# A change to a kernel

A Trainium2 kernel in raw Bass. Each change is traced through the code before it is run; then its result is given, and at the end why.

## The inputs

The reference program's inputs, by name, type and shape:

~~~text
L0_attn_x: float32 [8, 512, 256]
L0_attn_Wq: float32 [256, 256]
L0_attn_Wk: float32 [256, 256]
L0_attn_Wv: float32 [256, 256]
L0_attn_Wb: float32 [256, 4]
L0_attn_conv_q: float32 [256, 1, 4]
L0_attn_conv_k: float32 [256, 1, 4]
L0_attn_conv_v: float32 [256, 1, 4]
L0_attn_g: float32 [64]
L0_attn_Wo: float32 [256, 256]
L0_ffn_centroids: float32 [8, 256]
L0_ffn_ln_g: float32 [8, 256]
L0_ffn_ln_b: float32 [8, 256]
L0_ffn_w1: float32 [8, 256, 1024]
L0_ffn_b1: float32 [8, 1024]
L0_ffn_w2: float32 [8, 1024, 256]
L0_ffn_b2: float32 [8, 256]
~~~

## The kernel

This version passes the check below. Parts that the changes do not touch are left out, as marked.

~~~python
import concourse.bass as bass
from concourse import mybir
from contextlib import ExitStack
P = 128
D = 256
B, L = 8, 512
T = B * L
NT = T // P
TB = L // P
NH, HD = 4, 64
C = 64
NC = L // C
KS = 4
E, F = 8, 1024
FC = F // P
NBLK = NT + E - 1
EPS = 1e-5
LEVELS = [2, 4, 8, 16, 32]
# ... lines 19 to 32 stand in the diff
PRM = {}
_at = 0
for _n, _w in (("taps", 6 * KS), ("ln_g", E * 2), ("ln_b", E * 2), ("b1", E * FC), ("g", 1), ("cw", 2 * (E + NH))):
# ... lines 36 to 38 left out
def block_kernel(nc, x, con, ids, prm, wqkv, wo, w1, w2, b2, out):
# ... lines 40 to 42 left out
    with ctx:
        def sb(name, shape, dt=fp32):
            return ctx.enter_context(nc.sbuf_tensor(name, shape, dt))
        def sem(name):
            return ctx.enter_context(nc.semaphore(name))
# ... lines 48 to 53 left out
        def w1_of(slot, k, h):
            return W[:, bass.ds(slot * WE + (k * F + h * 512), 512)]
        def w2_of(slot, c):
            return W[:, bass.ds(slot * WE + (2 * F + c * D), D)]
        XX = sb("XX", [P, NT, D])
        CO = sb("CO", [P, CON_W])
        PR = sb("PR", [P, PRM_W])
        IDS = sb("IDS", [P, NT + NBLK], i32)
# ... lines 62 to 64 left out
        def con_(name, lo=0, n=None):
            a, w = CON[name]
            return CO[:, a + lo:a + lo + (w if n is None else n)]
        def prm_(name, lo=0, n=None):
# ... lines 69 to 80 stand in the diff
        BETA = sb("BETA", [P, NT, NH])
        SLOT = sb("SLOT", [P, NT], i32)
        EB = sb("EB", [P, 2, NBLK], i32)
        CUMB = sb("CUMB", [P, E], i32)
        IDX = sb("IDX", [P, NBLK], i32)
        XT = sb("XT", [P, 2, L])
        QKV = sb("QKV", [P, 6, L])
        KK = sb("KK", [P, TB, 3 * D])
        KTT = sb("KTT", [P, 4, L])
        RAW = [sb(f"RAW{i}", [P, KS - 1 + L]) for i in range(2)]
        SQ = sb("SQ", [P, 2, L])
        YS = sb("YS", [P, 2, L])
        RK = sb("RK", [P, TB, NH])
        CF = sb("CF", [P, TB, 2, NH])
        LL = sb("LL", [P, 2, L])
# ... lines 96 to 107 left out
        XN = [KKf[:, h * TB * D:(h + 1) * TB * D].rearrange("p (t d) -> p t d", d=D) for h in range(2)]
        XN2 = [KKf[:, 2 * TB * D:3 * TB * D].rearrange("p (t d) -> p t d", d=D),
               KTT[:, 0:2, :].rearrange("p c t -> p (c t)").rearrange("p (t d) -> p t d", d=D)]
        XTA = [KTT[:, 2:4, :], LL[:, :, :]]
        XG = sb("XG", [P, D])
        XGT = sb("XGT", [P, 2, P])
        H = sb("H", [P, 2, 512])
# ... lines 115 to 117 left out
        YT = [H[:, :, :].rearrange("p a b -> p (a b)").rearrange("p (t d) -> p t d", d=D),
# ... lines 119 to 123 left out
        PS = [ctx.enter_context(nc.psum_tensor(f"PS{i}", [P, 512], fp32)) for i in range(8)]
        s_ld_con = sem("ld_con")
        s_ld_x = [sem(f"ld_x{i}") for i in range(B)]
        s_ld_prm = sem("ld_prm")
        s_ld_ids = sem("ld_ids")
        s_x_ready = sem("x_ready")
# ... lines 130 to 132 left out
        s_xn2_ready = sem("xn2_ready")
        s_wait_carrier = sem("wait_carrier")
        s_xn2_stored = [sem(f"xn2_stored{i}") for i in range(2)]
        s_xt_ready = sem("xt_ready")
        s_xt_stored = [sem(f"xt_stored{i}") for i in range(2)]
# ... lines 138 to 146 left out
        s_yt_in = [sem(f"yt_in{i}") for i in range(2)]
        s_summed = sem("summed")
# ... lines 149 to 151 left out
        s_xn_ready = sem("xn_ready")
        s_xx_ready = sem("xx_ready")
        s_slots_ready = sem("slots_ready")
        s_rows_in = sem("rows_in")
# ... lines 156 to 174 stand in the diff
        s_y_ps = sem("y_ps")
        s_ht_dve = sem("ht_dve")
# ... lines 177 to 184 left out
        s_t1_done = sem("t1_done")
# ... lines 186 to 209 left out
        s_ysq_ready = sem("ysq_ready")
        s_qsq_ready = sem("qsq_ready")
# ... lines 212 to 223 stand in the diff
        s_xt_in = sem("xt_in")
        s_ksq_ready = sem("ksq_ready")
# ... lines 226 to 240 left out
            v = XY[:, half, tile * P:(tile + 1) * P].rearrange("p (n c) -> p n c", c=2 * s)
            return v[:, :, half * s:half * s + s]
# ... lines 243 to 253 stand in the diff
            for g in range(B):
                sp.dma_start(XX[:, g * TB:(g + 1) * TB, :],
                             x[g * L:(g + 1) * L, :].rearrange(rows, p=P)).then_inc(s_ld_x[g], 16)
# ... lines 257 to 259 left out
            for g in range(B):
                sp.wait_ge(s_ld_x[g], 16)
                sp.sem_inc(s_x_ready, 1)
            sp.wait_ge(s_ld_ids, 16)
            sp.dma_start(slot_token.rearrange("(p j) a -> p (j a)", p=P), IDS[:, NT:NT + NBLK]
# ... lines 265 to 267 left out
            def store_norms(i, h):
                sp.wait_ge(s_xn2_ready, 2 * i + h + 1)
                sp.sem_inc(s_wait_carrier, 1)
                sp.dma_start(ffn_rows[bass.ds((2 * i + h) * L, L), :].rearrange(rows, p=P),
                             XN2[h]).then_inc(s_xn2_stored[h], 16)
                sp.wait_ge(s_xt_ready, 2 * i + h + 1)
                sp.sem_inc(s_wait_carrier, 1)
                for k in range(2):
                    sp.dma_start(xn_cols[k, :, bass.ds((2 * i + h) * L, L)], XTA[h][:, k, :]
                                 ).then_inc(s_xt_stored[h], 16)
# ... lines 278 to 290 left out
            sp.wait_ge(s_slot_scattered, 16 * NT)
            sp.dma_start(IDX[:, :], slot_token.rearrange("(j p) a -> p (j a)", p=P),
                         allow_slow_non_contiguous=True).then_inc(s_idx_loaded, 16)
            for e in range(RING):
                sp.wait_ge(s_ld_w[e], 32)
                sp.sem_inc(s_w_ready, 1)
            sp.wait_ge(s_eblk_ready, 1)
            for e in range(RING, E):
                done = sp.value_load(CUMB[0:1, e - RING:e - RING + 1], min_val=0, max_val=NBLK)
                sp.wait_ge(s_finished, done + 1)
                sp.sem_inc(s_wait_carrier, 1)
                load_w(e)
                sp.wait_ge(s_ld_w[e], 32)
                sp.sem_inc(s_w_ready, 1)
            sp.wait_ge(s_y_out, 16 * NBLK)
            def fetch(g):
                if g >= 2:
                    sp.wait_ge(s_out_stored[g % 2], 16 * (g // 2))
                sp.dma_start(YT[g % 2], expert_rows[g * L:(g + 1) * L, :].rearrange(rows, p=P)
                             ).then_inc(s_yt_in[g % 2], 16)
            fetch(0)
            fetch(1)
            for g in range(B):
                sp.wait_ge(s_summed, g + 1)
                sp.dma_start(out[g * L:(g + 1) * L, :].rearrange(rows, p=P), YT[g % 2]
                             ).then_inc(s_out_stored[g % 2], 16)
                if g + 2 < B:
                    fetch(g + 2)
            for h in range(2):
                sp.wait_ge(s_out_stored[h], 16 * (B // 2))
        @block.gpsimd
        def _(pool):
# ... lines 323 to 325 left out
            pool.memset(SD[:, :, 0:1], 0.0).then_inc(s_sd_zero, 1)
            pool.memset(XG[:, :], 0.0).then_inc(s_xg_zero, 1)
# ... lines 328 to 333 stand in the diff
                for h in range(2):
                    residual(i, h)
            pool.wait_ge(s_slots_ready, 1)
            pool.wait_ge(s_slot_filled, 16)
            for t in range(NT):
                pool.indirect_dma_start(out=slot_token,
                                        out_offset=bass.IndirectOffsetOnAxis(ap=SLOT[:, t:t + 1], axis=0),
                                        in_=IDS[:, t:t + 1], in_offset=None).then_inc(s_slot_scattered, 16)
            def rows_of(j):
                pool.wait_ge(s_rows_in, 16 * j)
                pool.sem_inc(s_wait_carrier, 1)
                pool.tensor_copy(CUR[0][:, :], IDX[:, bass.ds(j, 1)]).then_inc(s_idx_cur[0], 1)
                pool.wait_ge(s_idx_cur[0], j + 1)
                pool.sem_inc(s_wait_carrier, 1)
                pool.wait_ge(s_xgt_ps, j)
                pool.sem_inc(s_wait_carrier, 1)
# ... lines 350 to 352 left out
            def put(j):
                pool.wait_ge(s_y_out, 16 * j)
                pool.sem_inc(s_wait_carrier, 1)
                pool.tensor_copy(CUR[1][:, :], IDX[:, bass.ds(j, 1)]).then_inc(s_idx_cur[1], 1)
                pool.wait_ge(s_idx_cur[1], j + 1)
                pool.sem_inc(s_wait_carrier, 1)
                pool.wait_ge(s_finished, j + 2)
                pool.sem_inc(s_wait_carrier, 1)
# ... lines 361 to 366 left out
            for h in range(2):
                pool.wait_ge(s_xn2_stored[h], 16 * (B // 2))
# ... lines 369 to 373 left out
            with pool.Fori(2, NBLK - 2) as j:
                rows_of(j + 2)
                put(j - 1)
            for j in range(NBLK - 2, NBLK + 1):
                put(j - 1)
            pool.wait_ge(s_y_out, 16 * NBLK)
        @block.vector
        def _(dve):
            n_chain = [0]
            def chain(ins):
                n_chain[0] += 1
                ins.then_inc(s_route_chain, 1)
# ... lines 386 to 445 stand in the diff
            te = [r.rearrange("p (t e) -> p t e", e=E) for r in RT]
            et = [r.rearrange("p (e t) -> p e t", e=E) for r in RT]
            dve.tensor_reduce(MX[:, :], aff, AX, ALU.max).then_inc(s_route_a, 1)
            dve.wait_ge(s_route_a, 1)
            chain(dve.tensor_tensor(te[0], aff, MX[:, :].unsqueeze(2).to_broadcast([P, NT, E]), ALU.is_ge))
            rank8 = con_("rank8").unsqueeze(1).to_broadcast([P, NT, E])
            chain(dve.tensor_tensor(te[1], te[0], rank8, ALU.mult))
            chain(dve.tensor_reduce(SCR[:, 0, :], te[1], AX, ALU.max))
            dve.tensor_tensor(te[2], rank8, SCR[:, 0, :].unsqueeze(2).to_broadcast([P, NT, E]), ALU.is_equal
                              ).then_inc(s_route_a, 1)
            dve.wait_ge(s_gate_exp, 2)
            chain(dve.tensor_scalar(ALPHA[:, :], ALPHA[:, :], 1.0, None, ALU.add))
            dve.reciprocal(ALPHA[:, :], ALPHA[:, :]).then_inc(s_gates_ready, 1)
            chain(dve.tensor_scalar(BETA[:, :, :], BETA[:, :, :], 1.0, None, ALU.add))
# ... lines 460 to 477 left out
            jb = RB[:, 0:NBLK * E].rearrange("p (j e) -> p j e", e=E)
            eb, e3, e6 = (RB[:, 512 + i * 64:512 + i * 64 + NBLK] for i in range(3))
            dve.tensor_copy(CUMB[:, :], RSM[:, 1, :]).then_inc(s_eblk_ready, 1)
            chain(dve.tensor_tensor(jb, con_("block_ids").rearrange("p (j e) -> p j e", e=E),
                                    RSM[:, 1, :].unsqueeze(1).to_broadcast([P, NBLK, E]), ALU.is_ge))
            chain(dve.tensor_reduce(eb, jb, AX, ALU.add))
            chain(dve.tensor_scalar(eb, eb, float(E - 1), None, ALU.min))
            dve.tensor_copy(EB[:, 0, :], eb).then_inc(s_eblk_ready, 1)
            chain(dve.tensor_scalar(e3, eb, float(RING), float(-RING), ALU.is_ge, ALU.mult))
            chain(dve.tensor_scalar(e6, eb, float(2 * RING), float(-RING), ALU.is_ge, ALU.mult))
            chain(dve.tensor_tensor(e3, e3, e6, ALU.add))
            dve.tensor_tensor(EB[:, 1, :], eb, e3, ALU.add).then_inc(s_eblk_ready, 1)
            dve.wait_ge(s_ld_prm, 16)
            dve.wait_ge(s_ld_wo, 16)
# ... lines 492 to 497 stand in the diff
                e = expert(j)
                dve.wait_ge(s_xgt_ps, j + 1)
                dve.wait_ge(s_h_ps, 2 * j)
                for k in range(2):
                    ins = dve.tensor_scalar(XGT[:, k, :], PS[6][:, k * P:(k + 1) * P],
                                            PR[:, bass.ds(e * 2 + (PRM["ln_g"][0] + k), 1)],
                                            PR[:, bass.ds(e * 2 + (PRM["ln_b"][0] + k), 1)], ALU.mult, ALU.add)
                ins.then_inc(s_xgt_ready, 1)
            def relu(j):
                e = expert(j)
                dve.wait_ge(s_ht_ps, 2 * j + 2)
                dve.wait_ge(s_y_ps, j)
                for c in range(4, FC):
                    ins = dve.tensor_scalar(HT[:, c, :], PS[6][:, (c - 4) * P:(c - 3) * P],
                                            PR[:, bass.ds(e * FC + (PRM["b1"][0] + c), 1)], 0.0, ALU.add, ALU.max)
                ins.then_inc(s_ht_dve, 1)
            def finish(j):
                e = expert(j)
                dve.wait_ge(s_y_ps, j + 1)
                dve.wait_ge(s_y_out, 16 * j)
# ... lines 518 to 531 stand in the diff
                else:
                    dve.wait_ge(s_conv, (6 * f + m) * (KS - 1) + j)
                v = QKV[:, m, :]
                dve.scalar_tensor_tensor(v, RAW[m % 2][:, j:j + L], prm_("taps", m * KS + j, 1), v,
                                         ALU.mult, ALU.add).then_inc(s_conv, 1)
            def back(b, more):
                f = b + 1
                first = isinstance(b, int) and b == 0
# ... lines 540 to 544 left out
                for h in range(2):
                    ins = dve.tensor_tensor(Q8[0][:, h], q8[h], q8[h], ALU.mult)
                ins.then_inc(s_q8_sq, 1)
                dve.wait_ge(s_k_rn, b + 1)
                if first:
                    dve.wait_ge(s_gates_ready, 2)
                beta = BETA[:, bass.ds(b * TB, TB), :]
                dve.tensor_tensor(CF[:, :, 1, :], CF[:, :, 0, :], beta, ALU.mult).then_inc(s_coef, 1)
# ... lines 553 to 558 stand in the diff
                        ps = PS[(1, 3)[t % 2]]
                        kk = KK[:, t, 0:2 * D].rearrange("p (a h d) -> p a h d", a=2, h=NH)
                        for a in range(2):
                            dve.tensor_tensor(kk[:, a], ps[:, 0:D].rearrange("p (h d) -> p h d", h=NH),
                                              CF[:, t, a, :].unsqueeze(2).to_broadcast([P, NH, HD]), ALU.mult)
                        dve.tensor_tensor(KK[:, t, 2 * D:3 * D].rearrange("p (h d) -> p h d", h=NH),
                                          ps[:, D:2 * D].rearrange("p (h d) -> p h d", h=NH),
                                          BETA[:, bass.ds(b * TB + t, 1), :].rearrange("p a h -> p (a h)")
                                          .unsqueeze(2).to_broadcast([P, NH, HD]), ALU.mult
                                          ).then_inc(s_t1_read, 1)
                    for _ in range(4):
                        part(todo)
                dve.wait_ge(s_kwu_ready, 4 * b)
                for u in range(2):
                    dve.wait_ge(s_a_done, 2 * b + u + 1)
                    dve.tensor_tensor(
# ... lines 575 to 577 left out
                        .to_broadcast([P, 2, 2, P]), ALU.mult).then_inc(s_ll_half, 1)
# ... lines 579 to 583 left out
                dve.tensor_tensor(XY[:, :, :].rearrange("p x (t c) -> p x t c", c=P),
                                  LL[:, :, :].rearrange("p x (t c) -> p x t c", c=P),
                                  con_("first_merge").rearrange("p (x c) -> p x c", x=2).unsqueeze(2)
                                  .to_broadcast([P, 2, TB, P]), ALU.mult).then_inc(s_xy_init, 1)
# ... lines 588 to 596 left out
                for l, s in enumerate(LEVELS):
                    dve.wait_ge(s_lv1_done, NL * b + l + 1)
                    dve.tensor_tensor(WV[:, :, :].rearrange("p x (t c) -> p x t c", t=TB),
                                      PS[2][:, :].rearrange("p (x t c) -> p x t c", x=2, t=TB),
                                      con_("merge", l * P, P).rearrange("p (x c) -> p x c", x=2).unsqueeze(2)
                                      .to_broadcast([P, 2, TB, P // 2]), ALU.mult).then_inc(s_lv1_read, 1)
# ... lines 603 to 619 left out
                dve.scalar_tensor_tensor(TT.rearrange("p (t c) -> p t c", c=P),
                                         XY[:, 1, :].rearrange("p (t c) -> p t c", c=P), 3.0,
                                         con_("minus_2i").unsqueeze(1).to_broadcast([P, TB, P]),
                                         ALU.mult, ALU.add).then_inc(s_tt_ready, 1)
                part(todo)
                for t in range(TB):
# ... lines 626 to 639 left out
                    dve.tensor_reduce(KWU[:, :, 2 * t:2 * t + 2], pp.rearrange("p c (n k) -> p c n k", n=2),
                                      AX, ALU.add).then_inc(s_kwu_ready, 1)
# ... lines 642 to 660 left out
                dve.tensor_tensor(Q8[5][:, :, :, :], WU8[:, 0:2], sd8, ALU.mult).then_inc(s_u8_b, 1)
# ... lines 662 to 678 left out
                dve.tensor_tensor(YS[:, :, :], YS[:, :, :], SQ[:, :, :], ALU.add).then_inc(s_ys_ready, 1)
# ... lines 680 to 684 left out
                for h in range(2):
                    dve.wait_ge(s_yn_r, 2 * b + h + 1)
                    dve.tensor_tensor(Y2[:, h, :], Y2[:, h, :], YS[:, h, :], ALU.mult).then_inc(s_o_ready, 1)
                if more:
                    for j in range(KS - 1):
# ... lines 690 to 712 stand in the diff
                    tap(0, m, j)
# ... lines 714 to 716 left out
            with dve.Fori(1, B - 2) as b:
# ... lines 718 to 789 stand in the diff
            act.activation(BETA[:, :, :], AB[:, :, E:E + NH], ACT.Exp, scale=-1.0).then_inc(s_gate_exp, 1)
            def hidden(j, h):
                act.wait_ge(s_h_ps, 2 * j + h + 1)
                if not (isinstance(j, int) and j == 0):
                    act.wait_ge(s_ht_ps, 2 * j + h - 1)
                act.activation(H[:, h, :], PS[4 + h][:, :], ACT.Copy).then_inc(s_h_act, 1)
            def relu(j):
                e = act.value_load(EB[0:1, 0, bass.ds(j, 1)], min_val=0, max_val=E - 1)
                act.wait_ge(s_ht_ps, 2 * j + 1)
                act.wait_ge(s_y_ps, j)
                for c in range(4):
                    ins = act.activation(HT[:, c, :], PS[6][:, c * P:(c + 1) * P], ACT.Relu,
# ... lines 802 to 815 stand in the diff
                    act.dma_start(XT[:, k, :], xn_cols[k, :, bass.ds(f * L, L)]).then_inc(s_xt_in, 16)
            def project(f, m):
                n = 6 * f + m
                act.wait_ge(s_proj_done, n + 1)
                if not (isinstance(f, int) and f == 0 and m < 2):
# ... lines 821 to 827 left out
                act.activation(RAW[m % 2][:, KS - 1:KS - 1 + L], PS[0][:, :], ACT.Copy)
                act.activation(QKV[:, m, :], PS[0][:, :], ACT.Copy, scale=prm_("taps", m * KS + KS - 1, 1)
# ... lines 830 to 840 left out
            def back(b, more):
# ... lines 842 to 850 left out
                act.activation(CF[:, :, 0, :], RK[:, :, :], ACT.Exp, scale=-0.5).then_inc(s_k_rn, 1)
# ... lines 852 to 854 left out
                act.activation(Q8[0][:, :, :, :], PS[3][:, 0:128].rearrange("p (h n c) -> p h n c", h=2, n=NC),
                               ACT.Ln).then_inc(s_q8_ln, 1)
                act.wait_ge(s_q8_ln, b + 1)
                act.activation(Q8[2][:, :, :, :], Q8[0][:, :, :, :], ACT.Exp, scale=-0.5).then_inc(s_q8_r, 1)
                act.activation(Q8[3][:, :, :, :], Q8[0][:, :, :, :], ACT.Exp, scale=0.5).then_inc(s_q8_n, 1)
                act.wait_ge(s_silu_q, b + 1)
                act.activation(SQ[:, :, :], QKV[:, 4:6, :], ACT.Square, scale=EPS ** 0.5).then_inc(s_qsq_ready, 1)
# ... lines 862 to 898 left out
                act.activation(YS[:, :, :], Y2[:, :, :], ACT.Square, scale=HD ** -0.5).then_inc(s_ysq_ready, 1)
# ... lines 900 to 904 left out
                for h in range(2):
                    act.wait_ge(s_yn_done, 2 * b + h + 1)
                    act.activation(YS[:, h, :], PS[2 + h][:, :], ACT.Ln).then_inc(s_yn_ln, 1)
                    act.wait_ge(s_yn_ln, 2 * b + h + 1)
                    act.activation(YS[:, h, :], YS[:, h, :], ACT.Exp, scale=-0.5).then_inc(s_yn_r, 1)
                if more:
                    project(f, 5)
                    if not (isinstance(b, int) and b == B - 2):
# ... lines 913 to 915 left out
                if more:
# ... lines 917 to 924 stand in the diff
            for h in range(2):
                act.wait_ge(s_xt_stored[h], 32 * (B // 2))
# ... lines 927 to 935 left out
            with act.Fori(1, B - 2) as b:
                back(b, True)
            back(B - 2, True)
            back(B - 1, False)
        @block.tensor
# ... lines 941 to 981 stand in the diff
                    pe.wait_ge(s_ht_dve, j - 1)
                for k in range(2):
                    ins = pe.transpose(PS[6][:, k * P:(k + 1) * P], XG[:, k * P:(k + 1) * P], ident)
                ins.then_inc(s_xgt_ps, 1)
            def slot_of(j):
                return pe.value_load(EB[0:1, 1, bass.ds(j, 1)], min_val=0, max_val=RING - 1)
            def up(j, h):
                slot = slot_of(j)
                if h == 0:
                    e = pe.value_load(EB[0:1, 0, bass.ds(j, 1)], min_val=0, max_val=E - 1)
                    pe.wait_ge(s_w_ready, e + 1)
                    pe.wait_ge(s_xgt_ready, j + 1)
                if not (isinstance(j, int) and j == 0):
                    pe.wait_ge(s_h_act, 2 * j + h - 1)
                for k in range(2):
                    ins = pe.matmul(PS[4 + h][:, :], XGT[:, k, :], w1_of(slot, k, h), start=(k == 0), stop=(k == 1))
                ins.then_inc(s_h_ps, 1)
            def turn(j, u):
                pe.wait_ge(s_h_act, 2 * j + u + 1)
                if u == 0:
                    pe.wait_ge(s_xgt_ready, j + 2 if is_block(j + 1) else j + 1)
                else:
                    pe.wait_ge(s_ht_act, j + 1)
                for c in range(4):
                    ins = pe.transpose(PS[6][:, c * P:(c + 1) * P], H[:, u, c * P:(c + 1) * P], ident)
                ins.then_inc(s_ht_ps, 1)
            def down(j, u):
                slot = slot_of(j)
                if u == 0:
                    pe.wait_ge(s_ht_act, j + 1)
                    pe.wait_ge(s_finished, j + 1)
                else:
                    pe.wait_ge(s_ht_dve, j + 1)
                for c in range(4 * u, 4 * u + 4):
                    ins = pe.matmul(PS[7][:, 0:D], HT[:, c, :], w2_of(slot, c), start=(c == 0), stop=(c == FC - 1))
# ... lines 1017 to 1035 stand in the diff
                    if m == 0:
                        pe.wait_ge(s_xt_in, 32 * f + 32)
# ... lines 1038 to 1041 left out
            def back(b, more):
                f = b + 1
                first = isinstance(b, int) and b == 0
# ... lines 1045 to 1054 left out
                pe.wait_ge(s_base_ready, 2 * b)
# ... lines 1056 to 1142 left out
                for h in range(2):
                    pe.matmul(PS[2 + h][:, :], con_("head_ones"), YS[:, h, :], start=True, stop=True
# ... lines 1145 to 1151 left out
                for u in range(2):
# ... lines 1153 to 1155 left out
                                            Y2[:, h, t * P:(t + 1) * P], WOG[:, h, :],
                                            start=(h == 0), stop=(h == 1))
# ... lines 1158 to 1165 stand in the diff
            pe.matmul(PS[7][:, 0:256], ones, RT[2], start=True, stop=True).then_inc(s_counts, 1)
            pe.wait_ge(s_ld_wqkv, 16)
# ... lines 1168 to 1173 left out
            with pe.Fori(1, B - 2) as b:
                back(b, True)
            back(B - 2, True)
            back(B - 1, False)
def constants():
    import numpy as np
    p = np.arange(P)[:, None]
    q = np.arange(P)[None, :]
    same_head = (p // HD == q // HD).astype(np.float32)
    lower = ((p // C == q // C) & (p > q)).astype(np.float32)
    parts = {
        "ident": np.eye(P), "ones": np.ones((P, P)), "head_ones": same_head,
        "head_cols": (p // HD == np.arange(2)[None, :]),
        "neg_strict": np.concatenate([-lower, -lower.T], 1),
        "minus_2i": -2.0 * np.eye(P),
        "tril_rows": np.tile((np.arange(CORR)[None, :] <= np.arange(B)[:, None]).reshape(1, -1), (P, 1)),
        "earlier": (p < q),
        "rank8": np.tile(E - np.arange(E), (P, 1)),
# ... lines 1192 to 1198 stand in the diff
    merge = []
    for s in LEVELS:
        n = np.arange(P // 2)[None, :]
        blk, c = n // s, n % s
        col, tcol = blk * 2 * s + c, blk * 2 * s + s + c
        merge.append((p == col) | ((p // (2 * s) == blk) & (p % (2 * s) >= s)))
        merge.append((p == tcol) | ((p // (2 * s) == blk) & (p % (2 * s) < s)))
    parts["merge"] = np.concatenate(merge, 1)
    out = np.zeros((P, CON_W), np.float32)
    for name, (at, w) in CON.items():
        out[:, at:at + w] = parts[name]
    ids = np.concatenate([P * np.arange(NT)[None, :] + p, np.full((P, NBLK), T)], 1).astype(np.int32)
    return out, ids
def kernel(L0_attn_x, L0_attn_Wq, L0_attn_Wk, L0_attn_Wv, L0_attn_Wb, L0_attn_conv_q, L0_attn_conv_k,
# ... lines 1213 to 1223 left out
    prm = np.concatenate([taps, by_part(L0_ffn_ln_g, 2), by_part(L0_ffn_ln_b, 2), by_part(L0_ffn_b1, FC),
                          np.tile(np.asarray(L0_attn_g), 2).reshape(P, 1),
# ... lines 1226 to 1238 left out
~~~

## The check

Each version is built for the chip and then run in the instruction-level simulator with its race detector on. The run must end, and the outputs must be finite and agree with the reference within bounds. A version can fail by a data race, a semaphore race, a deadlock, NaN or inf, wrong values, a read of memory that it has not written, or a refusal by the build. The simulator fills memory that was never written with NaN and refuses most reads of bytes that still belong to an earlier tile.

## Change 1, to the kernel above

~~~diff
--- before.py
+++ after.py
@@ -19,14 +19,15 @@
 NL = len(LEVELS)
 CORR = B
 RING = 3
-SETS = 7
+SETS = 6
+SLOTS = 33
 CON = {}
 _at = 0
 for _n, _w in (("ident", P), ("ones", P), ("head_ones", P),
                ("head_cols", 2), ("neg_strict", 2 * P), ("first_merge", 2 * P),
                ("merge", NL * P), ("minus_2i", P), ("tril_rows", B * CORR), ("earlier", P),
                ("rank8", E), ("thresholds", E * NT), ("block_ids", NBLK * E), ("not_first", E * NT),
-               ("eps", 1)):
+               ("eps", 1), ("eps_sq", 1)):
     CON[_n] = (_at, _w)
     _at += _w
 CON_W = _at
@@ -69,12 +70,11 @@
             a, w = PRM[name]
             return PR[:, a + lo:a + lo + (w if n is None else n)]
         ident, ones, eps = con_("ident"), con_("ones"), con_("eps")
+        eps_sq = con_("eps_sq")
         CW = prm_("cw").rearrange("p (k n) -> p k n", k=2)
         ST = [sb(f"ST{h}", [P, TB, 6]) for h in range(2)]
         MV = [sb(f"MV{h}", [P, TB, 2]) for h in range(2)]
-        MW = [sb(f"MW{h}", [P, TB, 2]) for h in range(2)]
-        RS = [sb(f"RS{h}", [P, 4, TB]) for h in range(2)]
-        AF = [sb(f"AF{h}", [E + NH, L]) for h in range(2)]
+        RS = sb("RS", [P, 4, NT])
         AB = sb("AB", [P, NT, E + NH])
         MX = sb("MX", [P, NT])
         ALPHA = sb("ALPHA", [P, NT])
@@ -156,19 +156,17 @@
         s_idx_cur = [sem(f"idx_cur{i}") for i in range(2)]
         s_xgt_ps = sem("xgt_ps")
         s_route_chain = sem("route_chain")
-        s_shift1 = sem("shift1")
-        s_stats2 = sem("stats2")
-        s_stats1 = sem("stats1")
-        s_rstd1 = sem("rstd1")
+        s_stats = sem("stats")
+        s_rstd = sem("rstd")
+        s_shift = sem("shift")
         s_xn_t = sem("xn_t")
-        s_rstd2 = sem("rstd2")
-        s_shift2 = sem("shift2")
         s_ab_ready = sem("ab_ready")
         s_route_a = sem("route_a")
         s_gate_exp = sem("gate_exp")
         s_gates_ready = sem("gates_ready")
         s_counts = sem("counts")
         s_wog_ready = sem("wog_ready")
+        s_base_ready = sem("base_ready")
         s_h_ps = sem("h_ps")
         s_xgt_ready = sem("xgt_ready")
         s_ht_ps = sem("ht_ps")
@@ -212,12 +210,8 @@
         s_ys_ready = sem("ys_ready")
         s_yn_r = sem("yn_r")
         s_o_ready = sem("o_ready")
-        s_base_ready = sem("base_ready")
-        s_rstd1_ln = sem("rstd1_ln")
-        s_rstd2_ln = sem("rstd2_ln")
-        s_aff_t = sem("aff_t")
-        s_aff_back = sem("aff_back")
-        s_aff_sb = sem("aff_sb")
+        s_rstd_ln = sem("rstd_ln")
+        s_aff_done = sem("aff_done")
         s_h_act = sem("h_act")
         s_ht_act = sem("ht_act")
         s_proj_done = sem("proj_done")
@@ -243,11 +237,24 @@
         def is_block(j):
             return not isinstance(j, int) or 0 <= j < NBLK
         def parts_of(b):
-            if isinstance(b, int):
-                js = {0: [-1, 0], B - 2: range(1 + SETS * (B - 3), NBLK + 1), B - 1: []}[b]
-            else:
-                js = [(b - 1) * SETS + (1 + r) for r in range(SETS)]
-            return iter([(j, part) for j in js for part in range(6)])
+            js = [SETS * b + (r + 1 - SETS) for r in range(SETS)]
+            if isinstance(b, int) and b == 0:
+                js = [-1, 0]
+            elif isinstance(b, int) and b == B - 1:
+                js = range(1 + SETS * (B - 2), NBLK + 1)
+            todo = [(j, part) for j in js for part in range(6)]
+            places = [[] for _ in range(SLOTS)]
+            for n, p in enumerate(todo):
+                if isinstance(b, int) and b == 0:
+                    places[SLOTS - len(todo) + n].append(p)
+                elif isinstance(b, int) and b == B - 1:
+                    places[n].append(p)
+                else:
+                    places[n * SLOTS // len(todo)].append(p)
+            if isinstance(b, int) and b == B - 1:
+                for g in range(B - 1):
+                    places[SLOTS - B + 1 + g].append((g, 6))
+            return iter(places)
         @block.sync
         def _(sp):
             sp.dma_start(CO[:, :], con).then_inc(s_ld_con, 16)
@@ -328,6 +335,8 @@
             def residual(i, h):
                 pool.wait_ge(s_xn_ready, 2 * i + h + 1)
                 pool.sem_inc(s_wait_carrier, 1)
+                pool.wait_ge(s_xn2_ready, 2 * i + h + 1)
+                pool.sem_inc(s_wait_carrier, 1)
                 v = XX[:, bass.ds((2 * i + h) * TB, TB), :]
                 pool.tensor_tensor(v, v, XN[h], ALU.add).then_inc(s_xx_ready, 1)
             with pool.Fori(0, B // 2) as i:
@@ -386,60 +395,46 @@
                 dve.wait_ge(s_route_chain, n_chain[0])
             def tile_of(g, t):
                 return XX[:, bass.ds(g * TB + t, 1), :].rearrange("p a d -> p (a d)")
-            def statistics(i):
-                for h in range(2):
-                    g = 2 * i + h
-                    dve.wait_ge(s_x_ready, g + 1)
-                    if not isinstance(i, int):
-                        dve.wait_ge(s_shift1, g - 1)
-                        dve.wait_ge(s_stats2, 2 * g - 2)
-                    for t in range(TB):
-                        ins = dve.bn_stats(ST[h][:, t, :], tile_of(g, t))
-                    ins.then_inc(s_stats1, 1)
-                    dve.wait_ge(s_stats1, 2 * g + 1)
-                    dve.sem_inc(s_wait_carrier, 1)
-                    for t in range(TB):
-                        ins = dve.bn_aggr(MV[h][:, t, :], ST[h][:, t, :])
-                    ins.then_inc(s_stats1, 1)
-            def normalise(i):
-                for h in range(2):
-                    g = 2 * i + h
-                    dve.wait_ge(s_rstd1, g + 1)
-                    dve.wait_ge(s_stats1, 2 * g + 2)
-                    dve.scalar_tensor_tensor(RS[h][:, 1, :], MV[h][:, :, 0], -1.0, RS[h][:, 0, :],
-                                             ALU.mult, ALU.mult).then_inc(s_shift1, 1)
-                    dve.wait_ge(s_shift1, g + 1)
-                    if not (isinstance(i, int) and i == 0):
-                        dve.wait_ge(s_xn_t, g - 1)
-                        dve.wait_ge(s_xn2_ready, g - 1)
-                        dve.wait_ge(s_xx_ready, g - 1)
-                    for t in range(TB):
-                        ins = dve.tensor_scalar(XN[h][:, t, :], tile_of(g, t), RS[h][:, 0, t:t + 1],
-                                                RS[h][:, 1, t:t + 1], ALU.mult, ALU.add)
-                    ins.then_inc(s_xn_ready, 1)
-                    dve.wait_ge(s_xn_ready, g + 1)
-                    for t in range(TB):
-                        ins = dve.bn_stats(ST[h][:, t, :], XN[h][:, t, :])
-                    ins.then_inc(s_stats2, 1)
-                    dve.wait_ge(s_stats2, 2 * g + 1)
-                    dve.sem_inc(s_wait_carrier, 1)
-                    for t in range(TB):
-                        ins = dve.bn_aggr(MW[h][:, t, :], ST[h][:, t, :])
-                    ins.then_inc(s_stats2, 1)
-            def second_shift(i):
-                for h in range(2):
-                    g = 2 * i + h
-                    dve.wait_ge(s_rstd2, g + 1)
-                    dve.wait_ge(s_stats2, 2 * g + 2)
-                    dve.scalar_tensor_tensor(RS[h][:, 3, :], MW[h][:, :, 0], -1.0, RS[h][:, 2, :],
-                                             ALU.mult, ALU.mult).then_inc(s_shift2, 1)
-            statistics(0)
-            normalise(0)
-            with dve.Fori(1, B // 2) as i:
-                statistics(i)
-                second_shift(i - 1)
-                normalise(i)
-            second_shift(B // 2 - 1)
+            def statistics(g, h):
+                dve.wait_ge(s_x_ready, g + 1)
+                for t in range(TB):
+                    ins = dve.bn_stats(ST[h][:, t, :], tile_of(g, t))
+                ins.then_inc(s_stats, 1)
+                dve.wait_ge(s_stats, 2 * g + 1)
+                dve.sem_inc(s_wait_carrier, 1)
+                for t in range(TB):
+                    ins = dve.bn_aggr(MV[h][:, t, :], ST[h][:, t, :])
+                ins.then_inc(s_stats, 1)
+            def normalise(i, h):
+                g = 2 * i + h
+                dve.wait_ge(s_rstd, g + 1)
+                dve.wait_ge(s_stats, 2 * g + 2)
+                for n in range(2):
+                    ins = dve.scalar_tensor_tensor(RS[:, 2 + n, bass.ds(g * TB, TB)],
+                                                   MV[h][:, :, 0], -1.0,
+                                                   RS[:, n, bass.ds(g * TB, TB)], ALU.mult, ALU.mult)
+                ins.then_inc(s_shift, 1)
+                dve.wait_ge(s_shift, g + 1)
+                if not (isinstance(i, int) and i == 0):
+                    dve.wait_ge(s_xn_t, g - 1)
+                    dve.wait_ge(s_xx_ready, g - 1)
+                for t in range(TB):
+                    ins = dve.tensor_scalar(XN[h][:, t, :], tile_of(g, t), RS[:, 0, bass.ds(g * TB + t, 1)],
+                                            RS[:, 2, bass.ds(g * TB + t, 1)], ALU.mult, ALU.add)
+                ins.then_inc(s_xn_ready, 1)
+            statistics(0, 0)
+            statistics(1, 1)
+            normalise(0, 0)
+            statistics(2, 0)
+            normalise(0, 1)
+            statistics(3, 1)
+            normalise(1, 0)
+            with dve.Fori(2, B // 2) as i:
+                statistics(2 * i, 0)
+                normalise(i - 1, 1)
+                statistics(2 * i + 1, 1)
+                normalise(i, 0)
+            normalise(B // 2 - 1, 1)
             dve.wait_ge(s_ab_ready, B)
             dve.wait_ge(s_ld_con, 16)
             aff = AB[:, :, 0:E]
@@ -492,6 +487,14 @@
             for k in range(2):
                 dve.tensor_scalar(WOG[:, k, :], WOG[:, k, :], prm_("g"), None, ALU.mult).then_inc(s_wog_ready, 1)
             dve.sem_inc(s_finished, 1)
+            def combine(g):
+                dve.wait_ge(s_yt_in[g % 2], 16 * (g // 2) + 16)
+                dve.wait_ge(s_base_ready, 2 * g + 2)
+                for t in range(TB):
+                    n = g * TB + t
+                    ins = dve.scalar_tensor_tensor(YT[g % 2][:, t, :], YT[g % 2][:, t, :], ALPHA[:, n:n + 1],
+                                                   XX[:, n, :], ALU.mult, ALU.add)
+                ins.then_inc(s_summed, 1)
             def expert(j):
                 return dve.value_load(EB[0:1, 0, bass.ds(j, 1)], min_val=0, max_val=E - 1)
             def rows_in(j):
@@ -518,14 +521,15 @@
                 dve.tensor_tensor(YO[:, :], PS[7][:, 0:D], B2[:, bass.ds(e, 1), :].rearrange("p a d -> p (a d)"),
                                   ALU.add).then_inc(s_finished, 1)
             def part(todo):
-                j, n = next(todo, (None, None))
-                if n == 0 and is_block(j + 1):
-                    rows_in(j + 1)
-                elif n == 1 and is_block(j - 1):
-                    finish(j - 1)
-                elif n == 4 and is_block(j):
-                    relu(j)
-                return n is not None
+                for j, n in next(todo):
+                    if n == 0 and is_block(j + 1):
+                        rows_in(j + 1)
+                    elif n == 1 and is_block(j - 1):
+                        finish(j - 1)
+                    elif n == 4 and is_block(j):
+                        relu(j)
+                    elif n == 6:
+                        combine(j)
             def tap(f, m, j):
                 if j == 0:
                     dve.wait_ge(s_proj_read, 6 * f + m + 1)
@@ -553,6 +557,10 @@
                 part(todo)
                 dve.wait_ge(s_coef, b + 1)
                 dve.wait_ge(s_wu_done, 4 * b)
+                if first:
+                    dve.wait_ge(s_xx_ready, B)
+                    for h in range(2):
+                        dve.wait_ge(s_xn2_stored[h], 16 * (B // 2))
                 for p in range(2):
                     for t in (2 * p, 2 * p + 1):
                         dve.wait_ge(s_t1_done, 4 * b + t + 1)
@@ -690,23 +698,11 @@
                         tap(f, 5, j)
                 part(todo)
                 part(todo)
-                if first:
-                    dve.wait_ge(s_xx_ready, B)
                 for u in range(2):
                     dve.wait_ge(s_wo_done, 2 * b + u + 1)
                     v = XX[:, bass.ds(b * TB + 2 * u, 2), :]
                     dve.tensor_tensor(v, PS[(1, 3)[u]][:, :].rearrange("p (t d) -> p t d", t=2), v, ALU.add
                                       ).then_inc(s_base_ready, 1)
-                while part(todo):
-                    pass
-            def combine(g):
-                dve.wait_ge(s_yt_in[g % 2], 16 * (g // 2) + 16)
-                dve.wait_ge(s_base_ready, 2 * g + 2)
-                for t in range(TB):
-                    n = g * TB + t
-                    ins = dve.scalar_tensor_tensor(YT[g % 2][:, t, :], YT[g % 2][:, t, :], ALPHA[:, n:n + 1],
-                                                   XX[:, n, :], ALU.mult, ALU.add)
-                ins.then_inc(s_summed, 1)
             dve.wait_ge(s_pads_zeroed, 1)
             for m in range(6):
                 for j in range(KS - 1):
@@ -718,72 +714,64 @@
                 back(b, True)
             back(B - 2, True)
             back(B - 1, False)
-            for g in range(B):
-                combine(g)
+            combine(B - 1)
         @block.scalar
         def _(act):
             log_exp = "natural_log_exp_and_others"
             act.preload_act_table_set(log_exp)
             act.wait_ge(s_ld_con, 16)
-            def rsqrt(out, in_, s_ln, ln_n, s_done):
-                act.activation(out, in_, ACT.Ln, bias=eps).then_inc(s_ln, 1)
-                act.wait_ge(s_ln, ln_n)
-                act.activation(out, out, ACT.Exp, scale=-0.5).then_inc(s_done, 1)
-            def first_rstd(i):
-                for h in range(2):
-                    g = 2 * i + h
-                    act.wait_ge(s_stats1, 2 * g + 2)
-                    if not (isinstance(i, int) and i == 0):
-                        act.wait_ge(s_xn_ready, g - 1)
-                    rsqrt(RS[h][:, 0, :], MV[h][:, :, 1], s_rstd1_ln, g + 1, s_rstd1)
-            def second_rstd(i):
-                for h in range(2):
-                    g = 2 * i + h
-                    act.wait_ge(s_stats2, 2 * g + 2)
-                    rsqrt(RS[h][:, 2, :], MW[h][:, :, 1], s_rstd2_ln, g + 1, s_rstd2)
-            def rest(i):
+            def scales(g, h):
+                act.wait_ge(s_stats, 2 * g + 2)
+                act.sem_inc(s_wait_carrier, 1)
+                var = MV[h][:, :, 1]
+                act.activation(RS[:, 0, bass.ds(g * TB, TB)], var, ACT.Ln, bias=eps)
+                act.activation(RS[:, 1, bass.ds(g * TB, TB)], var, ACT.Ln, scale=1.0 + EPS, bias=eps_sq
+                               ).then_inc(s_rstd_ln, 1)
+                act.wait_ge(s_rstd_ln, g + 1)
+                act.sem_inc(s_wait_carrier, 1)
+                act.activation(RS[:, 0:2, bass.ds(g * TB, TB)], RS[:, 0:2, bass.ds(g * TB, TB)], ACT.Exp,
+                               scale=-0.5).then_inc(s_rstd, 1)
+            def norms(i, h):
                 late = not (isinstance(i, int) and i == 0)
-                for h in range(2):
-                    g = 2 * i + h
-                    act.wait_ge(s_shift2, g + 1)
-                    act.wait_ge(s_rstd2, g + 1)
-                    if late:
-                        act.wait_ge(s_xn2_stored[h], 16 * i)
-                    for t in range(TB):
-                        ins = act.activation(XN2[h][:, t, :], XN[h][:, t, :], ACT.Identity,
-                                             scale=RS[h][:, 2, t:t + 1], bias=RS[h][:, 3, t:t + 1])
-                    ins.then_inc(s_xn2_ready, 1)
-                for h in range(2):
-                    g = 2 * i + h
-                    act.wait_ge(s_xn_t, g + 1)
-                    if late:
-                        act.wait_ge(s_aff_t, g - 1)
-                        act.wait_ge(s_xt_stored[h], 32 * i)
-                    for k in range(2):
-                        ins = act.activation(XTA[h][:, k, :], PS[2 * h + k][:, :], ACT.Copy)
-                    ins.then_inc(s_xt_ready, 1)
-                for h in range(2):
-                    g = 2 * i + h
-                    act.wait_ge(s_aff_t, g + 1)
-                    if late:
-                        act.wait_ge(s_aff_back, g - 1)
-                    act.activation(AF[h][:, :], PS[4 + h][0:E + NH, :], ACT.Copy).then_inc(s_aff_sb, 1)
-                for h in range(2):
-                    g = 2 * i + h
-                    act.wait_ge(s_aff_back, g + 1)
-                    act.activation(AB[:, bass.ds(g * TB, TB), :],
-                                   PS[6 + h][:, 0:TB * (E + NH)].rearrange("p (t n) -> p t n", t=TB), ACT.Copy
-                                   ).then_inc(s_ab_ready, 1)
-            first_rstd(0)
-            second_rstd(0)
-            first_rstd(1)
-            rest(0)
-            second_rstd(1)
-            with act.Fori(2, B // 2) as i:
-                first_rstd(i)
-                rest(i - 1)
-                second_rstd(i)
-            rest(B // 2 - 1)
+                g = 2 * i + h
+                act.wait_ge(s_shift, g + 1)
+                if late:
+                    act.wait_ge(s_xn2_stored[h], 16 * i)
+                act.sem_inc(s_wait_carrier, 1)
+                for t in range(TB):
+                    ins = act.activation(XN2[h][:, t, :], XX[:, bass.ds(g * TB + t, 1), :]
+                                         .rearrange("p a d -> p (a d)"), ACT.Identity,
+                                         scale=RS[:, 1, bass.ds(g * TB + t, 1)],
+                                         bias=RS[:, 3, bass.ds(g * TB + t, 1)])
+                ins.then_inc(s_xn2_ready, 1)
+                act.wait_ge(s_xn_t, g + 1)
+                if late:
+                    act.wait_ge(s_aff_done, g - 1)
+                    act.wait_ge(s_xt_stored[h], 32 * i)
+                for k in range(2):
+                    ins = act.activation(XTA[h][:, k, :], PS[2 * h + k][:, :], ACT.Copy)
+                ins.then_inc(s_xt_ready, 1)
+                if late or h:
+                    affinities(g - 1, 1 - h)
+            def affinities(g, h):
+                act.wait_ge(s_aff_done, g + 1)
+                act.activation(AB[:, bass.ds(g * TB, TB), :],
+                               PS[4 + h][:, 0:TB * (E + NH)].rearrange("p (t n) -> p t n", t=TB), ACT.Copy
+                               ).then_inc(s_ab_ready, 1)
+            scales(0, 0)
+            scales(1, 1)
+            norms(0, 0)
+            scales(2, 0)
+            norms(0, 1)
+            with act.Fori(1, B // 2 - 1) as i:
+                scales(2 * i + 1, 1)
+                norms(i, 0)
+                scales(2 * i + 2, 0)
+                norms(i, 1)
+            scales(B - 1, 1)
+            norms(B // 2 - 1, 0)
+            norms(B // 2 - 1, 1)
+            affinities(B - 1, 1)
             act.wait_ge(s_route_a, 1)
             act.wait_ge(s_ab_ready, B)
             act.activation(ALPHA[:, :], MX[:, :], ACT.Exp, scale=-1.0).then_inc(s_gate_exp, 1)
@@ -802,14 +790,13 @@
                                          bias=PR[:, bass.ds(e * FC + (PRM["b1"][0] + c), 1)])
                 ins.then_inc(s_ht_act, 1)
             def part(todo):
-                j, n = next(todo, (None, None))
-                if n == 2 and is_block(j):
-                    relu(j)
-                elif n == 3 and is_block(j + 1):
-                    hidden(j + 1, 0)
-                elif n == 5 and is_block(j + 1):
-                    hidden(j + 1, 1)
-                return n is not None
+                for j, n in next(todo):
+                    if n == 2 and is_block(j):
+                        relu(j)
+                    elif n == 3 and is_block(j + 1):
+                        hidden(j + 1, 0)
+                    elif n == 5 and is_block(j + 1):
+                        hidden(j + 1, 1)
             def load_xt(f):
                 act.wait_ge(s_proj_done, 6 * f)
                 for k in range(2):
@@ -917,8 +904,6 @@
                     squares_k(f)
                 part(todo)
                 part(todo)
-                while part(todo):
-                    pass
                 if more:
                     silu_q(f)
             act.wait_ge(s_ld_prm, 16)
@@ -941,41 +926,36 @@
         def _(pe):
             pe.wait_ge(s_ld_con, 16)
             pe.wait_ge(s_ld_prm, 16)
-            def norm(i):
-                late = not (isinstance(i, int) and i == 0)
-                for h in range(2):
-                    g = 2 * i + h
-                    pe.wait_ge(s_xn_ready, g + 1)
-                    if late:
-                        pe.wait_ge(s_xt_ready, g - 1)
+            def columns(i, h):
+                g = 2 * i + h
+                pe.wait_ge(s_xn_ready, g + 1)
+                if not (isinstance(i, int) and i == 0):
+                    pe.wait_ge(s_xt_ready, g - 1)
+                for k in range(2):
+                    for t in range(TB):
+                        ins = pe.transpose(PS[2 * h + k][:, t * P:(t + 1) * P],
+                                           XN[h][:, t, k * P:(k + 1) * P], ident)
+                ins.then_inc(s_xn_t, 1)
+            def affinities(i, h):
+                g = 2 * i + h
+                n = E + NH
+                pe.wait_ge(s_xt_ready, g + 1)
+                if not (isinstance(i, int) and i == 0):
+                    pe.wait_ge(s_ab_ready, g - 1)
+                for t in range(TB):
                     for k in range(2):
-                        for t in range(TB):
-                            ins = pe.transpose(PS[2 * h + k][:, t * P:(t + 1) * P],
-                                               XN[h][:, t, k * P:(k + 1) * P], ident)
-                    ins.then_inc(s_xn_t, 1)
-                for h in range(2):
-                    g = 2 * i + h
-                    pe.wait_ge(s_xt_ready, g + 1)
-                    if late:
-                        pe.wait_ge(s_aff_sb, g - 1)
-                    for k in range(2):
-                        ins = pe.matmul(PS[4 + h][0:E + NH, :], CW[:, k, :], XTA[h][:, k, :],
-                                        start=(k == 0), stop=(k == 1))
-                    ins.then_inc(s_aff_t, 1)
-                for h in range(2):
-                    g = 2 * i + h
-                    n = E + NH
-                    pe.wait_ge(s_aff_sb, g + 1)
-                    if late:
-                        pe.wait_ge(s_ab_ready, g - 1)
-                    pe.sem_inc(s_wait_carrier, 1)
-                    for t in range(TB):
-                        ins = pe.transpose(PS[6 + h][:, t * n:(t + 1) * n], AF[h][:, t * P:(t + 1) * P],
-                                           ident[0:n, 0:n])
-                    ins.then_inc(s_aff_back, 1)
-            norm(0)
+                        ins = pe.matmul(PS[4 + h][:, t * n:(t + 1) * n], XTA[h][:, k, t * P:(t + 1) * P],
+                                        CW[:, k, :], start=(k == 0), stop=(k == 1))
+                ins.then_inc(s_aff_done, 1)
+            columns(0, 0)
+            columns(0, 1)
+            affinities(0, 0)
             with pe.Fori(1, B // 2) as i:
-                norm(i)
+                columns(i, 0)
+                affinities(i - 1, 1)
+                columns(i, 1)
+                affinities(i, 0)
+            affinities(B // 2 - 1, 1)
             def rows_t(j):
                 pe.wait_ge(s_rows_in, 16 * j + 16)
                 if not (isinstance(j, int) and j == 0):
@@ -1017,19 +997,18 @@
                 if u:
                     ins.then_inc(s_y_ps, 1)
             def part(todo):
-                j, n = next(todo, (None, None))
-                if n == 0:
-                    if is_block(j + 1):
-                        rows_t(j + 1)
-                    if is_block(j - 1):
-                        down(j - 1, 0)
-                elif n == 1 and is_block(j - 1):
-                    down(j - 1, 1)
-                elif n in (2, 4) and is_block(j):
-                    turn(j, (n - 2) // 2)
-                elif n in (3, 5) and is_block(j + 1):
-                    up(j + 1, (n - 3) // 2)
-                return n is not None
+                for j, n in next(todo):
+                    if n == 0:
+                        if is_block(j + 1):
+                            rows_t(j + 1)
+                        if is_block(j - 1):
+                            down(j - 1, 0)
+                    elif n == 1 and is_block(j - 1):
+                        down(j - 1, 1)
+                    elif n in (2, 4) and is_block(j):
+                        turn(j, (n - 2) // 2)
+                    elif n in (3, 5) and is_block(j + 1):
+                        up(j + 1, (n - 3) // 2)
             def project(f, m, k):
                 if k == 0:
                     pe.wait_ge(s_proj_read, 6 * f + m)
@@ -1158,8 +1137,6 @@
                     ins.then_inc(s_wo_done, 1)
                 part(todo)
                 part(todo)
-                while part(todo):
-                    pass
             pe.wait_ge(s_route_a, 2)
             pe.wait_ge(s_ab_ready, B)
             pe.matmul(PS[6][:, 0:256], con_("earlier"), RT[2], start=True, stop=True)
@@ -1192,7 +1169,7 @@
         "thresholds": np.tile(P * np.arange(NT), (P, E)),
         "block_ids": np.tile(np.repeat(np.arange(NBLK), E), (P, 1)),
         "not_first": np.tile((np.arange(NT) > 0), (P, E)),
-        "eps": np.full((P, 1), EPS),
+        "eps": np.full((P, 1), EPS), "eps_sq": np.full((P, 1), EPS * EPS),
     }
     x1 = np.eye(P) + ((p == q + 1) & (p % 2 == 1))
     parts["first_merge"] = np.concatenate([x1, x1.T], 1)
~~~

### Trace

1. Hunks in order.
- Constants: `SETS = 6`, `SLOTS = 33`, column `eps_sq`.
- `RS` becomes one [P, 4, NT]; `MW` and `AF` go.
- Semaphores are renamed: `s_stats`, `s_rstd`, `s_shift`, `s_rstd_ln`, `s_aff_done`.
- `parts_of` returns 33 lists, with `(g, 6)` entries in the last batch.
- Pool `residual` also waits on `s_xn2_ready`.
- DVE norms are skewed; `combine` moves earlier; DVE waits on `s_xx_ready` and `s_xn2_stored` in the first `back`; the `while part(todo)` loops go.
- ACT: `scales`, `norms`, `affinities`. XN2 is now made from `XX`.
- PE: `columns`, and `affinities` straight into PS[4+h]. PS[6+h] is no longer used in the norms.
- `constants()` gains `eps_sq`.

2. Is the merged second norm the same value? The first scale is r = (v+e)^-0.5, and its output has variance v/(v+e). The product of both scales is ((v+e)(v/(v+e)+e))^-0.5 = (v + e·v + e²)^-0.5. The code gives `scale=1.0 + EPS, bias=eps_sq` with `EPS * EPS`, then Exp at -0.5. The shifts are `MV mean * -1 * RS[:, n]` into rows 2 and 3. DVE uses rows 0 and 2 on x, ACT rows 1 and 3 on x. The algebra holds.

3. Does `s_stats` count correctly? DVE order is stat 0, stat 1, norm 0, stat 2, norm 1, stat 3, norm 2; then i=2: stat 4, norm 3, stat 5, norm 4; i=3: stat 6, norm 5, stat 7, norm 6; last norm 7. Stat g makes 2g+1 then 2g+2, in order, so `wait_ge(s_stats, 2 * g + 1)` is exact. No group is missing.

4. Can stat g overwrite `MV[h]` or `ST[h]` while g-2 is in use? Stat 2 follows norm 0, which waited `s_stats >= 2` (bn_aggr done) and `s_rstd >= 1` (both Ln reads done, since Exp waited on `s_rstd_ln`). Its own reads of MV are covered by `wait_ge(s_shift, g + 1)`. Stat 4 follows norm 2, stat 5 norm 3, stat 7 norm 5. The removed waits are replaced.

5. ACT read-after-write on RS: the Exp waits `s_rstd_ln >= g+1`. Only the second Ln carries the increment, but the Trainium skill's TensorE page calls the ScalarE queue strict FIFO. `norms` reads RS row 1 after `s_shift >= g+1`, and DVE raised that only after `s_rstd >= g+1`. That closes transitively. Columns g*TB..g*TB+3 are private to a group.

6. ACT now reads `XX` in `norms` while Pool adds into `XX`. The read is ended by `s_xn2_ready`, and Pool waits `2 * i + h + 1` on it before `tensor_tensor(v, v, XN[h])`. The load is ordered through `s_x_ready`, DVE and `s_shift`. For XN[h], norm g waits `s_xn_t >= g-1` and `s_xx_ready >= g-1`. The dropped `s_xn2_ready` wait is unneeded as ACT no longer reads XN.

7. PE and banks. `columns` g waits `s_xt_ready >= g-1` before PS[2h], PS[2h+1]. `affinities` g waits `s_xt_ready >= g+1` and `s_ab_ready >= g-1` before PS[4+h]. Per t, the k=0 start clears the bank's bits and k=1 adds on the columns just written; earlier t groups are complete and keep data, as the Trainium skill's PSUM page states that only bits are cleared. Shapes: lhsT [128,128], rhs [128,12], out [128,12]; 48 columns. ACT reuses XTA[h] after `s_aff_done >= g-1` and `s_xt_stored[h] >= 32*i`.

8. Deadlock in the norms? ACT order: scales 0, 1, norms 0, scales 2, norms 1 (+ affinities 0), scales 3, norms 2 (+ aff 1), scales 4, norms 3 (+ aff 2). Norms 1 needs aff_done 1: PE columns 0, columns 1, affinities 0, and columns 1 needs xn_ready 2, from DVE norm 1 after stat 2. Norms 2 needs aff_done 2: PE columns 2, then affinities 1. DVE norm 2 needs xx_ready 1, from Pool after xn2_ready 1. Scales 4 needs stat 4, which follows norm 2. Last: scales 7 needs stat 7, after norm 5, which needs rstd 6 from scales 5. Norms 7, affinities 7 end it. Every edge points backward.

9. Blocks. b=0: -1, 0. b=1: 1..6. b=5: 25..30. b=6 (a Python int): 31..36. b=7: 37, 38, 39. NBLK=39, so `finish(38)` comes in j=39. All 39 are covered. Slots: 36 parts over 33 slots put n=0,1 in slot 0, n=12,13 in 11, n=24,25 in 22. Each pair is (j,0),(j,1), run in the old order on each engine.

10. Does each engine call `part` exactly 33 times? With fewer, trailing parts are lost; with more, `next(todo)` raises. Many calls lie in left-out lines (for example 603 to 619, 642 to 660, 862 to 898, 1056 to 1142), so the count cannot be formed. The printed lines show no disagreement.

11. `combine` in b=7: places 26..32 hold g=0..6, after the 18 block parts at 0..17. `combine(0)` needs `s_yt_in[0]`, SP after `s_y_out >= 16*39`; that needs finish(38), at slot 13. `s_base_ready >= 2g+2 <= 14` was met in b=6. `combine(2)` needs SP's store and fetch after `s_summed >= 1`. `combine(7)` stands after `back(B - 1)`. PE and ACT ignore n=6. No cycle. YT[0] is H, free once every block is out. YT[1]'s alias is left out, but SP's fetch into it already had no order against back(B-1) in the old code, so the new DVE write adds only a later touch by the same chain.

12. What did moving the b=0 parts to slots 21..32 remove? Formerly `rows_in(0)` waited, through PE and Pool, on `s_xn2_stored` before KK was written; XN2[0] lies in KK's last third, XN2[1] in KTT. The new waits stand before the first KK write: `s_xx_ready >= B` and `s_xn2_stored[h] >= 64` (four stores of 16 each). That closes KK for XN, XN2[0] and Pool's reads. KTT's writer is left out; KTT's width of 4 chunks of L matches a transpose of KK's first 2*D columns, which would come after `s_t1_read`. XTA's stores are waited on by ACT at `32 * (B // 2)` = 128.

13. PS[6] and PS[7] in routing: PE waits `s_ab_ready >= B` first, and the norms now leave those banks alone. PS[0] for the projection is free because affinities 7 waited `s_xt_ready >= 8`. XX in `base_ready` adds is after the moved `s_xx_ready` wait. Operands such as `RS[:, 0, bass.ds(.., 1)]` are [P,1] SBUF scalars, legal on both engines.

14. Weighing: no printed line yields a fault. The riskiest new access is DVE's KK write over stored XN2 data in the first `back`, closed by `dve.wait_ge(s_xn2_stored[h], 16 * (B // 2))`; ACT's read of XX is closed by Pool's wait on `s_xn2_ready`. What remains open is the unseen slot count and KTT's unseen writer. The forecast is a pass.

Verdict before the run: it passes the check (chance of passing: 80 in 100).

### Result

The version passed the check.

## Why change 1 passed

A near version failed with a data race:

~~~text
RaceCondition: Single-core race (core 0)
WRITE(KK) without proper synchronization with prior op READ(KK) which is Pool instruction #19, but this WRITE is only synchronized with Pool instructions through #17.
Prior Instruction I-287 :  PL TensorTensor out=[dt.float32@XX_set:R[Pool_tmp_294][[8192, 128], [1, 1024]]] in=[dt.float32@XX_set:R[Pool_tmp_294][[8192, 128], [1, 1024]], dt.float32@KK_set:[[3072, 128], [1, 1024]]] op=AluOpType.add  update:S[xx_ready]++1
Current Instruction I-1161 : DVE TensorTensor wait:S[t1_done]>=1 out=[dt.float32@KK_set:[[3072, 128], [1, 256]]] in=[dt.float32@PS1_set:[[512, 128], [1, 256]], dt.float32@CF_set:[[32, 128], [1, 4], [0, 64]]] op=AluOpType.mult 
~~~

From that version to this one (the hunks that bear on the fault; 7 others are left out):

~~~diff
--- before.py
+++ after.py
@@ -558,4 +558,8 @@
                 dve.wait_ge(s_coef, b + 1)
                 dve.wait_ge(s_wu_done, 4 * b)
+                if first:
+                    dve.wait_ge(s_xx_ready, B)
+                    for h in range(2):
+                        dve.wait_ge(s_xn2_stored[h], 16 * (B // 2))
                 for p in range(2):
                     for t in (2 * p, 2 * p + 1):
@@ -695,6 +699,4 @@
                 part(todo)
                 part(todo)
-                if first:
-                    dve.wait_ge(s_xx_ready, B)
                 for u in range(2):
                     dve.wait_ge(s_wo_done, 2 * b + u + 1)
~~~

The place likeliest to break is the first `back`, where DVE writes `KK` while `XN` and `XN2[0]` still lie in it. In the old kernel the first `part(todo)` stood before those writes and held `rows_in(0)`. Its `s_xgt_ps` wait reached, through PE and the gather, Pool code that stands after all residuals.

`places[SLOTS - len(todo) + n]` moves those parts to slots 21 to 32, so that indirect order is gone. The new `dve.wait_ge(s_xx_ready, B)` before the `KK` loop restores it: eight residual adds make `s_xx_ready` 8. The `s_xn2_stored` waits, 64 each, cover the stores out of `XN2[0]` in `KK` and `XN2[1]` in `KTT`.

The near version had the `s_xx_ready` wait only just before the `s_wo_done` waits, past the `KK` writes. Its message names that pair: Pool I-287, reading 1024 floats of `KK` (from `KK`'s start, so `XN[0]`), and DVE I-1161, writing `KK` on `S[t1_done]>=1`, synchronized only through Pool #17, not #19. The rule, from the message: a write needs an order after the prior engine's read. The overlap in `KK` comes from the code. The store half was not run alone.

On a chip. No chip run of this version is shown, and a pass in the simulator leaves that open.

The trace in hindsight. The forecast was right. Step 12 decided it: it found the order lost when the b=0 parts moved, and the two waits that replace it. Step 14 names `s_xn2_stored` for the riskiest access, while the near run failed on the pair that `s_xx_ready` closes; step 12 had both. Step 5 leans on strict FIFO for the first Ln's completion, which is a queue order. Steps 10, 11 and 12 rested on left-out lines: the 33 calls of `part`, the alias of `YT[1]`, and KTT's writer, guessed as a transpose of `KK`. The pass settles these for the checker only.

To carry over. When work is moved later in a pipelined kernel, list the waits it carried, and check that each buffer aliased onto an earlier phase still has a wait on every other engine's last read before its first new write.
